# Software pipelining of the routing phase: the next batch's transposes, logits and expert choice overlap the current batch's gather and hidden layer

A Trainium2 kernel in raw Bass, reviewed for correctness before it was run.

## The reference

~~~python
import numpy as np
import jax
import jax.numpy as jnp
def _softmax(x, axis=-1):
    return jax.nn.softmax(x, axis=axis)
def _gelu(x):
    return jax.nn.gelu(x, approximate=True)
def _silu(x):
    return jax.nn.silu(x)
def _sigmoid(x):
    return jax.nn.sigmoid(x)
def _layernorm(x, axis=-1, eps=1e-05):
    m = jnp.mean(x, axis=axis, keepdims=True)
    v = jnp.var(x, axis=axis, keepdims=True)
    return (x - m) / jnp.sqrt(v + eps)
def _scatter_add(tgt, idx, src, axis=0):
    return tgt.at[idx].add(src)
def _segment_sum(src, seg, n):
    return jax.ops.segment_sum(src, seg, n)
kernel_name = 'mk_decoder_postln_d1_seqx_r4_963f48'
def setup_inputs(seed: int=0):
    np.random.seed(seed)
    _w = jnp.asarray
    def _rec_inputs():
        import jax
        import jax.numpy as jnp
        _rk = jax.random.key(seed)
        x = -0.0002928 + 1 * jax.random.normal(jax.random.fold_in(_rk, 1), (4, 1024, 256), jnp.float32)
        _lenS = 1024 - jax.random.randint(jax.random.fold_in(_rk, 7), (4,), 0, max(1, 1024 // 4) + 1, jnp.int32)
        _lenS2 = 64 - jax.random.randint(jax.random.fold_in(_rk, 8), (4,), 0, max(1, 64 // 4) + 1, jnp.int32)
        _ctx_1024P = jax.random.normal(jax.random.fold_in(_rk, 11), (4, 16, 256), jnp.float32)
        _ctx_1024c = jax.random.dirichlet(jax.random.fold_in(_rk, 511), 0.3 * jnp.ones((16,), jnp.float32), (4, 64))
        _ctx_1024t = jnp.einsum('bsk,bkd->bsd', _ctx_1024c, _ctx_1024P)
        _ctx_1024t = _ctx_1024t * jax.lax.rsqrt(jnp.mean(jnp.square(_ctx_1024t)) + 1e-12) * 0.953939
        ctx_1024 = -1.39393e-06 + 0.999914 * (_ctx_1024t + 0.3 * jax.random.normal(jax.random.fold_in(_rk, 611), (4, 64, 256), jnp.float32))
        return (x, ctx_1024)
    x, ctx_1024 = _rec_inputs()
    def _L0_attn_setup():
        import jax, jax.numpy as jnp
        import numpy as np
        DIM = 256
        NUM_HEADS = 16
        HEAD_DIM = DIM // NUM_HEADS
        EPS = 1e-06
        def _apply_rope(q, k):
            B, N, H, D = q.shape
            half = D // 2
            freqs = 1.0 / 2500 ** (jnp.arange(0, half, dtype=jnp.float32) / half)
            t = jnp.arange(N, dtype=jnp.float32)
            freqs = jnp.outer(t, freqs)
            emb = jnp.concatenate([freqs, freqs], axis=-1)
            cos = jnp.cos(emb)[None, :, None, :]
            sin = jnp.sin(emb)[None, :, None, :]
            def rot(x):
                x1, x2 = (x[..., :half], x[..., half:])
                return jnp.concatenate([-x2, x1], axis=-1)
            return (q * cos + rot(q) * sin, k * cos + rot(k) * sin)
        def _rmsnorm(x, scale):
            var = jnp.mean(jnp.square(x.astype(jnp.float32)), axis=-1, keepdims=True)
            return (x * jax.lax.rsqrt(var + EPS) * scale).astype(x.dtype)
        key = jax.random.key(seed)
        ks = jax.random.split(key, 6)
        B, N = (4, 512)
        x = jax.random.normal(ks[0], (B, N, DIM), dtype=jnp.float32)
        lim_qkv = float(np.sqrt(6.0 / (DIM + 3 * DIM)))
        w_qkv = jax.random.uniform(ks[1], (DIM, 3 * DIM), jnp.float32, -lim_qkv, lim_qkv)
        q_scale = jnp.ones((HEAD_DIM,), jnp.float32)
        k_scale = jnp.ones((HEAD_DIM,), jnp.float32)
        lim_p = float(np.sqrt(6.0 / (DIM + DIM)))
        w_proj = jax.random.uniform(ks[2], (DIM, DIM), jnp.float32, -lim_p, lim_p)
        b_proj = jnp.zeros((DIM,), jnp.float32)
        return {'x': x, 'w_qkv': w_qkv, 'q_scale': q_scale, 'k_scale': k_scale, 'w_proj': w_proj, 'b_proj': b_proj}
    _L0_attn_all = _L0_attn_setup()
    _L0_attn_in = {k: v for k, v in _L0_attn_all.items() if k in ('w_qkv', 'q_scale', 'k_scale', 'w_proj', 'b_proj')}
    del _L0_attn_all
    def _L0_xattn_setup():
        import jax, jax.numpy as jnp
        import numpy as np
        DIM = 256
        NUM_HEADS = 16
        HEAD_DIM = DIM // NUM_HEADS
        key = jax.random.key(seed)
        ks = jax.random.split(key, 11)
        B, N, C = (2, 512, DIM)
        s = 1.0 / np.sqrt(C)
        inp = {'q': jax.random.normal(ks[0], (B, N, C), jnp.float32), 'k': jax.random.normal(ks[1], (B, N, C), jnp.float32), 'v': jax.random.normal(ks[2], (B, N, C), jnp.float32), 'Wq': jax.random.normal(ks[3], (C, C), jnp.float32) * s, 'bq': jnp.zeros((C,), jnp.float32), 'Wk': jax.random.normal(ks[4], (C, C), jnp.float32) * s, 'bk': jnp.zeros((C,), jnp.float32), 'Wv': jax.random.normal(ks[5], (C, C), jnp.float32) * s, 'bv': jnp.zeros((C,), jnp.float32), 'Wo': jax.random.normal(ks[6], (C, C), jnp.float32) * s, 'bo': jnp.zeros((C,), jnp.float32)}
        return inp
    _L0_xattn_all = _L0_xattn_setup()
    _L0_xattn_in = {k: v for k, v in _L0_xattn_all.items() if k in ('Wq', 'bq', 'Wk', 'bk', 'Wv', 'bv', 'Wo', 'bo')}
    del _L0_xattn_all
    def _L0_ffn_setup():
        import jax, jax.numpy as jnp
        import numpy as np
        DM, NEXPERTS, SETS, ESIZE = (256, 32, 4, 32)
        B, S = (2, 2048)
        key = jax.random.key(seed)
        ks = jax.random.split(key, 7)
        sc = 0.02
        return {'x': jax.random.normal(ks[0], (B, S, DM), jnp.float32), 'Wc': jax.random.normal(ks[1], (DM, NEXPERTS, SETS), jnp.float32) * sc, 'bc': jax.random.normal(ks[2], (NEXPERTS, SETS), jnp.float32) * sc, 'W1': jax.random.normal(ks[3], (NEXPERTS, SETS, DM, ESIZE), jnp.float32) * sc, 'b1': jax.random.normal(ks[4], (NEXPERTS, SETS, ESIZE), jnp.float32) * sc, 'W2': jax.random.normal(ks[5], (NEXPERTS, SETS, DM, ESIZE), jnp.float32) * sc, 'b2': jax.random.normal(ks[6], (NEXPERTS, SETS, DM), jnp.float32) * sc}
    _L0_ffn_all = _L0_ffn_setup()
    _L0_ffn_in = {k: v for k, v in _L0_ffn_all.items() if k in ('Wc', 'bc', 'W1', 'b1', 'W2', 'b2')}
    del _L0_ffn_all
    return {'x': x, 'ctx_1024': ctx_1024, 'L0_attn_w_qkv': _L0_attn_in['w_qkv'], 'L0_attn_q_scale': _L0_attn_in['q_scale'], 'L0_attn_k_scale': _L0_attn_in['k_scale'], 'L0_attn_w_proj': _L0_attn_in['w_proj'], 'L0_attn_b_proj': _L0_attn_in['b_proj'], 'L0_xattn_Wq': _L0_xattn_in['Wq'], 'L0_xattn_bq': _L0_xattn_in['bq'], 'L0_xattn_Wk': _L0_xattn_in['Wk'], 'L0_xattn_bk': _L0_xattn_in['bk'], 'L0_xattn_Wv': _L0_xattn_in['Wv'], 'L0_xattn_bv': _L0_xattn_in['bv'], 'L0_xattn_Wo': _L0_xattn_in['Wo'], 'L0_xattn_bo': _L0_xattn_in['bo'], 'L0_ffn_Wc': _L0_ffn_in['Wc'], 'L0_ffn_bc': _L0_ffn_in['bc'], 'L0_ffn_W1': _L0_ffn_in['W1'], 'L0_ffn_b1': _L0_ffn_in['b1'], 'L0_ffn_W2': _L0_ffn_in['W2'], 'L0_ffn_b2': _L0_ffn_in['b2']}
def reference(x, ctx_1024, L0_attn_w_qkv, L0_attn_q_scale, L0_attn_k_scale, L0_attn_w_proj, L0_attn_b_proj, L0_xattn_Wq, L0_xattn_bq, L0_xattn_Wk, L0_xattn_bk, L0_xattn_Wv, L0_xattn_bv, L0_xattn_Wo, L0_xattn_bo, L0_ffn_Wc, L0_ffn_bc, L0_ffn_W1, L0_ffn_b1, L0_ffn_W2, L0_ffn_b2):
    import jax
    import jax.numpy as jnp
    def _L0_attn_ref(x, w_qkv, q_scale, k_scale, w_proj, b_proj):
        import jax, jax.numpy as jnp
        import numpy as np
        DIM = 256
        NUM_HEADS = 16
        HEAD_DIM = DIM // NUM_HEADS
        EPS = 1e-06
        def _apply_rope(q, k):
            B, N, H, D = q.shape
            half = D // 2
            freqs = 1.0 / 2500 ** (jnp.arange(0, half, dtype=jnp.float32) / half)
            t = jnp.arange(N, dtype=jnp.float32)
            freqs = jnp.outer(t, freqs)
            emb = jnp.concatenate([freqs, freqs], axis=-1)
            cos = jnp.cos(emb)[None, :, None, :]
            sin = jnp.sin(emb)[None, :, None, :]
            def rot(x):
                x1, x2 = (x[..., :half], x[..., half:])
                return jnp.concatenate([-x2, x1], axis=-1)
            return (q * cos + rot(q) * sin, k * cos + rot(k) * sin)
        def _rmsnorm(x, scale):
            var = jnp.mean(jnp.square(x.astype(jnp.float32)), axis=-1, keepdims=True)
            return (x * jax.lax.rsqrt(var + EPS) * scale).astype(x.dtype)
        B, N, C = x.shape
        qkv = jnp.einsum('bnc,cd->bnd', x, w_qkv).reshape(B, N, 3, NUM_HEADS, HEAD_DIM)
        q, k, v = (qkv[:, :, 0], qkv[:, :, 1], qkv[:, :, 2])
        q = _rmsnorm(q, q_scale)
        k = _rmsnorm(k, k_scale)
        q, k = _apply_rope(q, k)
        q = q.astype(jnp.float32) * HEAD_DIM ** (-0.5)
        k = k.astype(jnp.float32)
        v = v.astype(jnp.float32)
        logits = jnp.einsum('bqhd,bkhd->bhqk', q, k)
        attn = jax.nn.softmax(logits, axis=-1)
        out = jnp.einsum('bhqk,bkhd->bqhd', attn, v).reshape(B, N, C)
        return jnp.einsum('bnc,cd->bnd', out, w_proj) + b_proj
    def _L0_xattn_ref(q, k, v, Wq, bq, Wk, bk, Wv, bv, Wo, bo):
        import jax, jax.numpy as jnp
        import numpy as np
        DIM = 256
        NUM_HEADS = 16
        HEAD_DIM = DIM // NUM_HEADS
        B, Nq, C = q.shape
        Nkv = k.shape[1]
        H, D = (NUM_HEADS, HEAD_DIM)
        qh = (q @ Wq.T + bq).reshape(B, Nq, H, D).transpose(0, 2, 1, 3)
        kh = (k @ Wk.T + bk).reshape(B, Nkv, H, D).transpose(0, 2, 1, 3)
        vh = (v @ Wv.T + bv).reshape(B, Nkv, H, D).transpose(0, 2, 1, 3)
        scale = D ** (-0.5)
        attn = jax.nn.softmax(jnp.einsum('bhqd,bhkd->bhqk', qh, kh) * scale, axis=-1)
        out = jnp.einsum('bhqk,bhkd->bhqd', attn, vh)
        out = out.transpose(0, 2, 1, 3).reshape(B, Nq, C)
        return out @ Wo.T + bo
    def _L0_ffn_ref(x, Wc, bc, W1, b1, W2, b2):
        import jax, jax.numpy as jnp
        import numpy as np
        DM, NEXPERTS, SETS, ESIZE = (256, 32, 4, 32)
        B, S = (2, 2048)
        b, s, d = x.shape
        g = Wc.shape[1]
        grouped = x.reshape(b, s // g, g, d)
        logits = jnp.einsum('bntd,des->bntes', grouped, Wc) + bc
        tie = jnp.linspace(0.0, 1e-06, g, dtype=x.dtype).reshape(-1, 1, 1)
        logits = logits + tie
        perm = (logits == jnp.max(logits, axis=-3, keepdims=True)).astype(x.dtype)
        permuted = jnp.einsum('bntd,bntes->bnesd', grouped, perm)
        inner = jax.nn.relu(jnp.einsum('bnesd,esdf->bnesf', permuted, W1) + b1)
        result_permuted = jnp.einsum('bnesf,esdf->bnesd', inner, W2) + b2
        result = jnp.einsum('bnesd,bntes->bntd', result_permuted, perm)
        return result.reshape(b, s, d)
    x = _layernorm(x + _L0_attn_ref(x, L0_attn_w_qkv, L0_attn_q_scale, L0_attn_k_scale, L0_attn_w_proj, L0_attn_b_proj), axis=-1)
    x = _layernorm(x + _L0_xattn_ref(x, ctx_1024, ctx_1024, L0_xattn_Wq, L0_xattn_bq, L0_xattn_Wk, L0_xattn_bk, L0_xattn_Wv, L0_xattn_bv, L0_xattn_Wo, L0_xattn_bo), axis=-1)
    x = _layernorm(x + _L0_ffn_ref(x, L0_ffn_Wc, L0_ffn_bc, L0_ffn_W1, L0_ffn_b1, L0_ffn_W2, L0_ffn_b2), axis=-1)
    return x
_drawn_inputs = setup_inputs
def setup_inputs(seed=0):
    import zlib
    import numpy as np
    out = dict(_drawn_inputs(seed))
    spreads = {'L0_attn_q_scale': (1.0, 0.6),
     'L0_attn_k_scale': (1.0, 0.6),
     'L0_attn_b_proj': (0.0, 0.1),
     'L0_xattn_bq': (0.0, 0.278),
     'L0_xattn_bk': (0.0, 0.8),
     'L0_xattn_bv': (0.0, 0.1),
     'L0_xattn_bo': (0.0, 0.1)}
    factors = {'L0_ffn_b1': 8.0}
    for name, (base, spread) in spreads.items():
        noise = np.random.default_rng([zlib.crc32(name.encode()), seed]).standard_normal(out[name].shape)
        drawn = base * np.exp(spread * noise) if base else spread * noise
        out[name] = jnp.asarray(drawn.astype(out[name].dtype))
    for name, factor in factors.items():
        out[name] = (out[name] * factor).astype(out[name].dtype)
    return out
~~~

## The kernel before

This version passed the check below.

Parts that the change does not touch are left out, as marked.

~~~python
from contextlib import ExitStack
import concourse.bass as bass
from concourse import mybir
F32 = mybir.dt.float32
BF16 = mybir.dt.bfloat16
I32 = mybir.dt.int32
ACT = mybir.ActivationFunctionType
ALU = mybir.AluOpType
AX = mybir.AxisListType
P = 128
B, N, C = 4, 1024, 256
H, D = 16, 16
KT = N // P
HG = 4
GPB = H // HG
GROUPS = B * GPB
VW = 32
SPLIT = 3
Q_PART = [0, 0, 0, 1, 1, 2]
K_PART = [0, 1, 2, 0, 1, 0]
STACK = D * len(Q_PART)
SHIFT = 2
AHEAD = 6
PAIRS = B * KT // 2
LOOP_PAIRS = PAIRS - AHEAD
RMS_EPS = 1e-6
LN_EPS = 1e-5
SAFE_LOGIT = 60.0
MAGIC = float(0x5F3759DF)
PROBS = 4
QW = N // HG
def wait(eng, sem, value):
    if not (isinstance(value, int) and value <= 0):
        eng.wait_ge(sem, value)
def newton_rsqrt(nc, link, y, t, hv, v):
    bits = y.bitcast(I32)
# ... lines 37 to 43 left out
def attention_phases(nc, io, qk_parts, v_scratch, attn_scratch, shift_scratch):
    with ExitStack() as ctx:
        def sb(name, shape, dt):
            return ctx.enter_context(nc.sbuf_tensor(name, shape, dt))
        def psum(name, shape):
            return ctx.enter_context(nc.psum_tensor(name, shape, F32))
# ... lines 50 to 78 left out
        S = [psum(f"S{n}", [P, N]) for n in range(2)]
        O = psum("O", [P, N])
        X = [psum(f"X{n}", [P, 512]) for n in range(2)]
# ... lines 82 to 97 left out
        ROPE_LINKS = 1 + 2 + 11
        def dve_products(dve, s, link, n, pair):
# ... lines 100 to 108 left out
            link(nc.vector.tensor_tensor(rope_view(rb[:])[:, :, :, half:D], rope_view(raw[:])[:, :, :, 0:half],
                                         table(rope_s, half, D), ALU.mult))
            nc.vector.tensor_tensor(ra[:], ra[:], rb[:], ALU.add).then_inc(s["rotated"], 1)
        def dve_norm(dve, s, link, n):
            dve.wait_ge(s["sq_ready"], n + 1)
# ... lines 114 to 117 left out
            nc.vector.tensor_tensor(qn[:].rearrange("p u (h d) -> p (u h) d", d=D),
                                    ra[:].rearrange("p u (h d) -> p (u h) d", d=D),
                                    rstd[:, :, None].to_broadcast([P, 4 * H, D]), ALU.mult).then_inc(s["qn_ready"], 1)
        def dve_rest(dve, s, n, u, bank, hi_sem, hi_count):
            dve.wait_ge(hi_sem, hi_count)
# ... lines 123 to 130 left out
        def pool_parts(pool, s, n):
            def flat(t):
                return t.rearrange("p c u t -> p (c u t)")
            pool.wait_ge(s["t_taken"], n * 2 + 4)
            nc.gpsimd.tensor_tensor(flat(parts[:, 1]), flat(rest[:]), zeros[:], ALU.add).then_inc(s["mid_ready"], 1)
            pool.wait_ge(s["mid_ready"], n + 1)
            nc.gpsimd.tensor_tensor(flat(parts[:, 2]), flat(rest[:]), flat(parts[:, 1]),
                                    ALU.subtract).then_inc(s["parts_ready"], 1)
        def load_x(eng, s, pair):
            eng.dma_start(xT[:], io["xT"][:, :, bass.ds(pair * 2 * P, 2 * P)]).then_inc(s["x_loaded"], 16)
        def sp_store_v(sp, s, pair):
            sp.dma_start(v_scratch[bass.ds(pair, 1)].rearrange("o u p h w -> p (o u) (h w)"),
# ... lines 143 to 150 left out
        PARTS_WRITTEN = 16 * SPLIT * 2
        def projection_semaphores(stack, tag):
            names = ("x_loaded", "qk_ps", "v_ps", "t_ps", "raw_ready", "sq_ready", "v_ready", "hi_ready",
                     "rotated", "qn_ready", "t_taken", "mid_ready", "parts_ready", "v_written", "parts_written")
            return {n: stack.enter_context(nc.semaphore(f"{tag}_{n}")) for n in names}
# ... lines 156 to 158 left out
        with ExitStack() as stage:
            s = projection_semaphores(stage, "a")
            const_loaded = stage.enter_context(nc.semaphore("const_loaded"))
            tables_loaded = stage.enter_context(nc.semaphore("tables_loaded"))
            table_step = stage.enter_context(nc.semaphore("table_step"))
            rope_step = stage.enter_context(nc.semaphore("a_rope_step"))
            zeros_set = stage.enter_context(nc.semaphore("zeros_set"))
            pad_set = stage.enter_context(nc.semaphore("pad_set"))
            block = stage.enter_context(nc.Block())
            def run_pairs(eng, body):
                with eng.Fori(0, AHEAD - 2) as it:
                    body(it, 2)
# ... lines 171 to 173 left out
            def _(sp):
                sp_credits(sp, s)
                load_x(sp, s, 0)
                sp.dma_start(wqkv[:], io["w_qkv"]).then_inc(const_loaded, 16)
                sp.dma_start(scales[:, 0, :], io["q_scale"].to_broadcast([P, D])).then_inc(tables_loaded, 16)
                sp.dma_start(scales[:, 1, :], io["k_scale"].to_broadcast([P, D])).then_inc(tables_loaded, 16)
                sp.dma_start(cos[:], io["cos"]).then_inc(tables_loaded, 16)
                sp.dma_start(sin[:], io["sin"]).then_inc(tables_loaded, 16)
                sp.dma_start(ident[:], io["ident"]).then_inc(const_loaded, 16)
                sp.wait_ge(s["v_ps"], 2)
                load_x(sp, s, 1)
                sp.wait_ge(s["v_ready"], 4)
                sp_store_v(sp, s, 0)
                def body(it, more):
                    if more:
                        sp.wait_ge(s["v_ready"], it * 2 + 6)
# ... lines 190 to 198 left out
            def _(pe):
# ... lines 200 to 207 left out
                project(0)
                def body(it, more):
                    if more:
                        project(it + 1)
# ... lines 212 to 217 left out
            def _(act):
# ... lines 219 to 221 left out
                def evacuate(pair):
                    for u in range(2):
                        act.wait_ge(s["qk_ps"], pair * 2 + u + 1)
                        if u == 0:
                            act.wait_ge(s["rotated"], pair + 1)
                            wait(act, s["sq_ready"], pair)
                        nc.scalar.copy(raw[:, u, :], S[u][:, 0:512]).then_inc(s["raw_ready"], 1)
                        if u == 0:
                            act.wait_ge(s["v_written"], pair * 16 + 16)
# ... lines 231 to 233 left out
                evacuate(0)
                def body(it, more):
                    if more:
                        evacuate(it + 1)
# ... lines 238 to 245 left out
            def _(dve):
# ... lines 247 to 274 left out
                dve_products(dve, s, linker(0), 0, 0)
                def body(it, more):
                    dve_norm(dve, s, linker(it * ROPE_LINKS + 1), it)
                    if more:
# ... lines 279 to 283 left out
            def _(pool):
                pool.sem_inc(s["parts_ready"], 1)
                nc.gpsimd.memset(zeros[:], 0.0).then_inc(zeros_set, 1)
                pool.wait_ge(zeros_set, 1)
                nc.gpsimd.memset(kst[STACK:P, :, :, :], 1.0).then_inc(zeros_set, 1)
                pool.wait_ge(zeros_set, 2)
                nc.gpsimd.memset(qst[STACK:P, :, :, :], 0.0).then_inc(zeros_set, 1)
                pool.wait_ge(zeros_set, 3)
                pool_square(pool, s, 0)
                def body(it, more):
                    if more:
                        pool_square(pool, s, it + 1)
                    pool_parts(pool, s, it)
                run_pairs(pool, body)
        with ExitStack() as stage:
            s = projection_semaphores(stage, "m")
            def sem(name):
                return stage.enter_context(nc.semaphore(name))
# ... lines 302 to 311 left out
            LOADS = 16 * (2 * len(Q_PART) + 1)
            TILES = HG * KT
            WITH, WITHOUT = LOOP_PAIRS // 2, GROUPS // 2 - 1 - LOOP_PAIRS // 2
            def run_groups(eng, body):
                with eng.Fori(0, WITH) as jj:
                    for par in range(2):
# ... lines 318 to 371 left out
            def _(pe):
# ... lines 373 to 421 left out
                def row_maxima(i, par):
                    with pe.If(general < 1):
# ... lines 424 to 434 left out
                        pe.wait_ge(row_taken, (i + 1) * TILES + 2)
                        pe.transpose(S[0][0:TILES, 0:P], rmax[:], ident[:]).then_inc(rows_turned, 1)
                        pe.wait_ge(shift_loaded, (i + 1) * 16)
                def first_tiles(i, par, previous, projected=False):
                    row_maxima(i, par)
                    pe.wait_ge(stacks_loaded[par], (i // 2) * LOADS + LOADS)
# ... lines 441 to 589 left out
CHUNK = 4
CW = CHUNK * P
CHUNKS = B * N // CW
KC = 64
PAIRH = H // 2
NORM_LINKS = 4 + 11
# ... lines 596 to 608 left out
def cross_attention_phase(nc, io, attn_scratch, x_all, w1):
    with ExitStack() as ctx:
        def sb(name, shape, dt=F32):
            return ctx.enter_context(nc.sbuf_tensor(name, shape, dt))
        def psum(name, shape):
            return ctx.enter_context(nc.psum_tensor(name, shape, F32))
        def sem(name):
            return ctx.enter_context(nc.semaphore(name))
# ... lines 617 to 648 left out
        W = [psum(f"W{n}", [P, 2 * 512]) for n in range(2)]
        SS = [psum(f"SS{n}", [P, 2 * 512]) for n in range(2)]
# ... lines 651 to 659 left out
        max_ready, w1_loaded = sem("max_ready"), sem("w1_loaded")
        def run_chunks(eng, body):
            body(-2, True, False, False, False)
            body(-1, True, True, False, False)
# ... lines 664 to 669 left out
        PREP_DVE = 2 + B
# ... lines 671 to 819 left out
        def _(act):
# ... lines 821 to 835 left out
            def body(c, a, b, m, l):
                if m:
                    expo(c, 0)
                if l:
                    act.wait_ge(full["V"], c)
                    wait(act, full["O"], c - 1)
                    nc.scalar.copy(oT[:].rearrange("p c t -> p (c t)"), W[1][:]).then_inc(taken["V"], 1)
                if b:
                    act.wait_ge(full["x1T"], c + 2)
                    wait(act, full["q"], c + 1)
                    nc.scalar.copy(x1T[:].rearrange("p c t -> p (c t)"), W[0][:]).then_inc(taken["x1T"], 1)
                if m:
                    expo(c, 1)
                if a:
                    act.wait_ge(full["aT"], c + 3)
                    wait(act, full["proj"], c + 2)
                    nc.scalar.copy(aT[:].rearrange("p c t -> p (c t)"), W[1][:]).then_inc(taken["aT"], 1)
                if m:
                    expo(c, 2)
# ... lines 855 to 874 left out
                if l:
                    for t in range(CHUNK):
                        ins = scaled(1, t, x_all[:, bass.ds((c - 1) * CHUNK + t, 1), :].rearrange("p o c -> p (o c)"), y2)
                    ins.then_inc(x2_ready, 1)
            run_chunks(act, body)
        @block.vector
        def _(dve):
            dve.wait_ge(context_loaded, 16 * 9)
            for m in range(2):
                dve.wait_ge(full["prep"], m + 1)
                nc.vector.tensor_scalar(kT[:, m].rearrange("p b k -> p (b k)"), W[m][:, 0:B * KC],
                                        cols[:, 1, m:m + 1], None, ALU.add).then_inc(taken["prep"], 1)
            for b in range(B):
                dve.wait_ge(full["prep"], 3 + b)
                nc.vector.tensor_tensor(vrow[:, b], W[b % 2][:, 0:C], rows["bv"][:], ALU.add) \
                    .then_inc(dve_step, 1)
                dve.wait_ge(dve_step, b + 1)
                nc.vector.tensor_tensor(vbd_all[:, b], vrow[:, b].rearrange("p (h d) -> p h d", d=2 * D),
                                        half_mask[:, None, :].to_broadcast([P, PAIRH, 2 * D]), ALU.mult) \
                    .then_inc(taken["prep"], 1)
            for b in range(B):
                for m in range(2):
                    ins = nc.vector.tensor_tensor(kbd[:, b, m],
                                                  kT[:, m, b, None, :].to_broadcast([P, P // D, KC]),
                                                  head_mask[:, :, None].to_broadcast([P, P // D, KC]), ALU.mult)
            ins.then_inc(k_ready, 1)
            def norm(first, last, start):
# ... lines 902 to 914 left out
            def sums(c, t):
                dve.wait_ge(exp_done, c * CHUNK + t + 1)
                nc.vector.tensor_reduce(total[:, t % 2, :], pr[:, t % 2, :].rearrange("p (h k) -> p h k", k=KC),
                                        AX.X, ALU.add).then_inc(total_ready, 1)
                dve.wait_ge(total_ready, c * CHUNK + t + 1)
                wait(dve, normalised, c * CHUNK + t - 1)
                nc.vector.reciprocal(rden[:, t % 2, :], total[:, t % 2, :]).then_inc(rden_ready, 1)
            def add_x(y, bank, k):
                return nc.vector.tensor_tensor(y[:], bank[:].rearrange("p (t c) -> p t c", c=C),
                                               x_all[:, bass.ds(k * CHUNK, CHUNK), :], ALU.add)
            def body(c, a, b, m, l):
                if m:
# ... lines 927 to 950 left out
            def attend(c, t):
                dve.wait_ge(full["S"], c * CHUNK + t + 1)
                s = SS[t % 2][:].rearrange("p (h k) -> p h k", k=KC)
                nc.vector.tensor_reduce(mx[:, t % 2, :], s, AX.X, ALU.max).then_inc(max_ready, 1)
                dve.wait_ge(max_ready, c * CHUNK + t + 1)
                wait(dve, exp_done, c * CHUNK + t - 1)
                nc.vector.tensor_tensor(z[:, t % 2, :].rearrange("p (h k) -> p h k", k=KC), s,
                                        mx[:, t % 2, :, None].to_broadcast([P, H, KC]), ALU.subtract) \
                    .then_inc(z_ready, 1)
            run_chunks(dve, body)
        @block.gpsimd
        def _(pool):
            pool.wait_ge(weights_loaded, 16 * 5)
            pool.wait_ge(x_first_in, 16)
            for k in range(CHUNKS):
                if k == 1:
                    pool.wait_ge(x_rest_in, 16)
                x = x_all[:, k * CHUNK:(k + 1) * CHUNK, :]
                nc.gpsimd.tensor_tensor(x, x, rows["b_proj"][:, None, :].to_broadcast([P, CHUNK, C]), ALU.add) \
                    .then_inc(proj_bias_added, 1)
            def body(c, a, b, m, l):
                if b:
                    pool.wait_ge(x1_ready, c + 2)
                    nc.gpsimd.tensor_tensor(x_all[:, bass.ds((c + 1) * CHUNK, CHUNK), :], x1[:],
                                            rows["bo"][:, None, :].to_broadcast([P, CHUNK, C]), ALU.add) \
                        .then_inc(out_bias_added, 1)
                if m:
                    for t in range(CHUNK):
                        pool.wait_ge(rden_ready, c * CHUNK + t + 1)
                        wait(pool, full["pT"], c * CHUNK + t - 1)
                        nc.gpsimd.tensor_tensor(pn[:, t % 2, :].rearrange("p (h k) -> p h k", k=KC),
                                                pr[:, t % 2, :].rearrange("p (h k) -> p h k", k=KC),
                                                rden[:, t % 2, :, None].to_broadcast([P, H, KC]), ALU.mult) \
                            .then_inc(normalised, 1)
            run_chunks(pool, body)
GT = 32
ES = 128
F = 32
QUADS = ES // 4
GB = N // GT
GALL = B * GB
HALF_C = C // 2
def route_phase(nc, io, x_all, w1, perm_all, inner):
    with ExitStack() as ctx:
        def sb(name, shape, dt=F32):
            return ctx.enter_context(nc.sbuf_tensor(name, shape, dt))
        def sem(name):
            return ctx.enter_context(nc.semaphore(name))
        ident, identb = sb("ident3", [P, P]), sb("ident3b", [P, P], BF16)
        w1 = w1[:].rearrange("p (c e f) -> p c e f", c=2, f=F)
        wc = sb("wc", [P, 2, ES])
        b1 = sb("b1", [P, QUADS])
        bc = sb("bc", [P, 1])
        tie = sb("tie", [P, GT])
        xs = sb("xs", [P, KT, C])
        xT = sb("xT3", [P, 2, N])
        lg = sb("lg", [P, N])
        gmax = sb("gmax", [P, GB])
        permT = sb("permT", [P, N], BF16)
        perm = sb("perm", [P, KT, ES], BF16)
        xp = sb("xp", [P, SPLIT, KT, C], BF16)
        taken_x = sb("taken_x", [P, 2, ES, GB])
        banks = [ctx.enter_context(nc.psum_tensor(f"R{n}", [P, 512], F32)) for n in range(8)]
        loaded = sem("loaded3")
        xs_ready, turned, xT_ready, logits_done = sem("xs_ready"), sem("turned"), sem("xT_ready"), sem("logits_done")
        lg_step, perm_ready, perm_turned, perm_out = sem("lg_step"), sem("perm_ready"), sem("perm_turned"), sem("perm_out")
        hi_ready, rest_ready, mid_ready, lo_ready = sem("hi3"), sem("rest3"), sem("mid3"), sem("lo3")
        gathered, got_act, got_dve = sem("gathered"), sem("got_act"), sem("got_dve")
        hidden_done, hidden_out = sem("hidden_done"), sem("hidden_out")
        zeros_set, perm_kept = sem("zeros_set3"), sem("perm_kept")
        block = ctx.enter_context(nc.Block())
        @block.sync
        def _(sp):
            for dst, src in ((ident[:], io["ident"]), (wc[:], io["Wc"]), (b1[:], io["b1"]), (bc[:], io["bc"]),
                             (tie[:], io["tie"].to_broadcast([P, GT]))):
                sp.dma_start(dst, src).then_inc(loaded, 16)
        @block.gpsimd
        def _(pool):
            nc.gpsimd.memset(inner[:], 0.0).then_inc(zeros_set, 1)
            pool.sem_inc(lo_ready, 1)
            with pool.Fori(0, B) as b:
                pool.wait_ge(rest_ready, b + 1)
                nc.gpsimd.tensor_tensor(xp[:, 2], xs[:], xp[:, 1], ALU.subtract).then_inc(lo_ready, 1)
        @block.tensor
        def _(pe):
            pe.wait_ge(loaded, 16 * 5)
            with pe.Fori(0, B) as b:
                pe.wait_ge(xs_ready, b + 1)
                for ci in range(2):
                    for half in range(2):
                        for t in range(4):
                            mm = pe.transpose(banks[ci * 2 + half][:, t * P:(t + 1) * P],
                                              xs[:, half * 4 + t, ci * P:(ci + 1) * P], ident[:])
                mm.then_inc(turned, 1)
                pe.wait_ge(xT_ready, b + 1)
                for half in range(2):
                    for ci in range(2):
                        mm = pe.matmul(banks[4 + half][:], wc[:, ci, :], xT[:, ci, half * 512:(half + 1) * 512],
                                       start=(ci == 0), stop=(ci == 1))
                mm.then_inc(logits_done, 1)
                pe.wait_ge(perm_ready, b + 1)
                for t in range(KT):
                    mm = pe.transpose(banks[6][:].bitcast(BF16)[:, t * ES:(t + 1) * ES],
                                      permT[:, t * P:(t + 1) * P], identb[:])
                mm.then_inc(perm_turned, 1)
                pe.wait_ge(perm_out, b + 1)
                pe.wait_ge(lo_ready, b + 2)
                for k in range(KT // 2):
                    if k >= 2:
                        pe.wait_ge(got_act, b * (KT // 2) + k - 1)
                        pe.wait_ge(got_dve, b * (KT // 2) + k - 1)
                    for t in range(2):
                        for ci in range(2):
                            for part in range(SPLIT):
                                for g in range(4):
                                    mm = pe.matmul(banks[(k % 2) * 4 + g][:, (t * 2 + ci) * ES:(t * 2 + ci + 1) * ES],
                                                   xp[g * GT:(g + 1) * GT, part, 2 * k + t, ci * P:(ci + 1) * P],
                                                   perm[g * GT:(g + 1) * GT, 2 * k + t, :],
                                                   start=(part == 0), stop=(part == SPLIT - 1))
                    mm.then_inc(gathered, 1)
                pe.wait_ge(got_act, (b + 1) * (KT // 2))
                pe.wait_ge(got_dve, (b + 1) * (KT // 2))
                for q in range(QUADS):
                    for ci in range(2):
                        for j in range(4):
                            mm = pe.matmul(banks[q // 16][j * F:(j + 1) * F, (q % 16) * GB:(q % 16 + 1) * GB],
                                           w1[:, ci, 4 * q + j, :], taken_x[:, ci, 4 * q + j, :],
                                           start=(ci == 0), stop=(ci == 1))
                mm.then_inc(hidden_done, 1)
        def gather_out(copy, k, g):
            src = banks[(k % 2) * 4 + g][:].rearrange("p (t c e) -> p t c e", t=2, c=2)
            for ci in range(2):
                ins = copy(taken_x[:, ci].rearrange("p e (t g) -> p t e g", g=4)[:, 2 * k:2 * k + 2, :, g],
                           src[:, :, ci, :])
            return ins
        @block.scalar
        def _(act):
            with act.Fori(0, B) as b:
                act.wait_ge(turned, b + 1)
                for ci in range(2):
                    for half in range(2):
                        ins = nc.scalar.copy(xT[:, ci, half * 512:(half + 1) * 512], banks[ci * 2 + half][:])
                ins.then_inc(xT_ready, 1)
                nc.scalar.copy(xp[:, 0], xs[:]).then_inc(hi_ready, 1)
                act.wait_ge(mid_ready, b + 1)
                nc.scalar.copy(xp[:, 1], xs[:]).then_inc(rest_ready, 1)
                act.wait_ge(perm_turned, b + 1)
                nc.scalar.copy(perm[:].rearrange("p t e -> p (t e)"), banks[6][:].bitcast(BF16)).then_inc(perm_out, 1)
                for k in range(KT // 2):
                    act.wait_ge(gathered, b * (KT // 2) + k + 1)
                    for g in range(2):
                        ins = gather_out(nc.scalar.copy, k, g)
                    ins.then_inc(got_act, 1)
        @block.vector
        def _(dve):
            dve.wait_ge(loaded, 16 * 5)
            nc.vector.tensor_copy(identb[:], ident[:])
            dve.wait_ge(zeros_set, 1)
            with dve.Fori(0, B) as b:
                dve.wait_ge(lo_ready, b + 1)
                nc.vector.tensor_copy(xs[:], x_all[:, bass.ds(b * KT, KT), :]).then_inc(xs_ready, 1)
                dve.wait_ge(hi_ready, b + 1)
                nc.vector.tensor_tensor(xs[:], xs[:], xp[:, 0], ALU.subtract).then_inc(mid_ready, 1)
                dve.wait_ge(logits_done, b + 1)
                for half in range(2):
                    ins = nc.vector.scalar_tensor_tensor(
                        out=lg[:, half * 512:(half + 1) * 512].rearrange("p (g t) -> p g t", t=GT),
                        in0=banks[4 + half][:].rearrange("p (g t) -> p g t", t=GT), scalar=bc[:, 0:1],
                        in1=tie[:, None, :].to_broadcast([P, GB // 2, GT]), op0=ALU.add, op1=ALU.add)
                ins.then_inc(lg_step, 1)
                dve.wait_ge(lg_step, b * 3 + 1)
                by_group = lg[:].rearrange("p (g t) -> p g t", t=GT)
                nc.vector.tensor_reduce(gmax[:], by_group, AX.X, ALU.max).then_inc(lg_step, 1)
                dve.wait_ge(lg_step, b * 3 + 2)
                nc.vector.tensor_tensor(permT[:].rearrange("p (g t) -> p g t", t=GT), by_group,
                                        gmax[:, :, None].to_broadcast([P, GB, GT]), ALU.is_equal) \
                    .then_inc(perm_ready, 1)
                dve.wait_ge(perm_ready, b + 1)
                nc.vector.tensor_copy(perm_all[:, bass.ds(b * N, N)], permT[:]).then_inc(perm_kept, 1)
                for k in range(KT // 2):
                    dve.wait_ge(gathered, b * (KT // 2) + k + 1)
                    for g in range(2, 4):
                        ins = gather_out(nc.vector.tensor_copy, k, g)
                    ins.then_inc(got_dve, 1)
                dve.wait_ge(hidden_done, b + 1)
                for half in range(2):
                    ins = nc.vector.tensor_tensor(
                        lg[:, half * 512:(half + 1) * 512].rearrange("p (q g) -> p q g", g=GB),
                        banks[half][:].rearrange("p (q g) -> p q g", g=GB),
                        b1[:, half * 16:(half + 1) * 16, None].to_broadcast([P, 16, GB]), ALU.add)
                ins.then_inc(lg_step, 1)
                dve.wait_ge(lg_step, b * 3 + 3)
                for j in range(4):
                    ins = nc.vector.tensor_scalar(
                        inner[j * F:(j + 1) * F, :, j, bass.ds(b * GB, GB)],
                        lg[j * F:(j + 1) * F, :].rearrange("p (q g) -> p q g", g=GB), 0.0, None, ALU.max)
                ins.then_inc(hidden_out, 1)
                dve.wait_ge(hidden_out, b + 1)
def combine_phase(nc, io, x_all, w1, perm_all, inner, out):
    with ExitStack() as ctx:
        def sb(name, shape, dt=F32):
            return ctx.enter_context(nc.sbuf_tensor(name, shape, dt))
        def sem(name):
            return ctx.enter_context(nc.semaphore(name))
        ident = sb("ident4", [P, P])
        w2 = w1[:, 0:QUADS * HALF_C].rearrange("p (q d) -> p q d", d=HALF_C)
        permf = w1[:, QUADS * HALF_C:QUADS * HALF_C + B * N]
        b2 = sb("b2", [ES, HALF_C])
        res = sb("res", [P, GALL, ES])
        resT = sb("resT", [P, 2, 4, HALF_C])
        LAST = 4
        LT = B * KT // LAST
        stats = sb("stats4", [P, LAST, LT, 6])
        mv = sb("mv4", [P, LAST, LT, 2])
        var, ln_t, ln_h, ln_r, ln_m = (sb(n, [P, LAST, LT]) for n in ("var4", "ln_t4", "ln_h4", "ln_r4", "ln_m4"))
        factors = sem("factors4")
        outer_banks = [ctx.enter_context(nc.psum_tensor(f"E{n}", [P, 512], F32)) for n in range(4)]
        turn_banks = [ctx.enter_context(nc.psum_tensor(f"T{n}", [P, 512], F32)) for n in range(2)]
        sum_banks = [ctx.enter_context(nc.psum_tensor(f"Y{n}", [P, 512], F32)) for n in range(2)]
        loaded, w2_loaded = sem("loaded4"), sem("w2_loaded")
        outer_done, out_act, out_dve = sem("outer_done"), sem("out_act"), sem("out_dve")
        rows_turned, rows_act, rows_dve = sem("rows_turned4"), sem("rows_act"), sem("rows_dve")
        summed, added = sem("summed"), sem("added")
        permf_ready, ln_step, normed, stored = sem("permf_ready"), sem("ln_step"), sem("normed"), sem("stored")
        block = ctx.enter_context(nc.Block())
        TILES = B * KT
        @block.sync
        def _(sp):
            sp.dma_start(ident[:], io["ident"]).then_inc(loaded, 16)
            with sp.Fori(0, 2) as c:
                sp.wait_ge(summed, c * (TILES // 4) + 1)
                sp.dma_start(w2, io["W2T"][:, bass.ds(c, 1)].rearrange("p o q d -> p (o q) d")) \
                    .then_inc(w2_loaded, 16)
                sp.dma_start(b2[:], io["b2"][:, bass.ds(c, 1)].rearrange("e o d -> e (o d)")).then_inc(w2_loaded, 16)
            for k in range(CHUNKS):
                sp.wait_ge(normed, k + 1)
                sp.dma_start(out[:, k * CHUNK:(k + 1) * CHUNK], x_all[:, k * CHUNK:(k + 1) * CHUNK]) \
# ... lines 1188 to 1190 left out
        def _(pe):
            pe.sem_inc(summed, 1)
            pe.wait_ge(loaded, 16)
            pe.wait_ge(permf_ready, 1)
            with pe.Fori(0, 2) as c:
                pe.wait_ge(w2_loaded, c * 32 + 32)
                for q in range(QUADS):
                    if q >= 4:
                        pe.wait_ge((out_act, out_dve)[q % 2], c * (QUADS // 2) + q // 2 - 1)
                    pe.matmul(outer_banks[q % 4][:], w2[:, q, :], inner[:, q].rearrange("p j g -> p (j g)"),
                              start=True, stop=True).then_inc(outer_done, 1)
                pe.wait_ge(out_act, (c + 1) * (QUADS // 2))
                pe.wait_ge(out_dve, (c + 1) * (QUADS // 2))
                def combine(k):
                    pe.wait_ge((rows_act, rows_dve)[k % 2], c * (TILES // 2) + k // 2 + 1)
                    y = sum_banks[(k // 4) % 2]
                    if k % 4 == 0 and k >= 8:
                        pe.wait_ge(added, c * (TILES // 4) + k // 4 - 1)
                    for first in (True, False):
                        for g in range(4):
                            mm = pe.matmul(y[g * GT:(g + 1) * GT, (k % 4) * HALF_C:(k % 4 + 1) * HALF_C],
                                           permf[:, k * P + g * GT:k * P + (g + 1) * GT],
                                           b2[:] if first else resT[:, k % 2, g, :],
                                           start=first, stop=not first)
                    if k % 4 == 3:
                        mm.then_inc(summed, 1)
                for k in range(TILES):
                    if k >= 2:
                        pe.wait_ge((rows_act, rows_dve)[k % 2], c * (TILES // 2) + k // 2)
                    for g in range(4):
                        mm = pe.transpose(turn_banks[k % 2][:, g * HALF_C:(g + 1) * HALF_C],
                                          res[:, 4 * k + g, :], ident[:])
                    mm.then_inc(rows_turned, 1)
                    if k >= 1:
                        combine(k - 1)
                combine(TILES - 1)
                pe.wait_ge(added, (c + 1) * (TILES // 4))
        def experts_out(copy, q):
            return copy(res[:, :, 4 * q:4 * q + 4].rearrange("p g j -> p j g"),
                        outer_banks[q % 4][:].rearrange("p (j g) -> p j g", j=4))
        def evacuate(eng, copy, c, which, out_sem, rows_sem, extra):
            for q in range(which, QUADS, 2):
                eng.wait_ge(outer_done, c * QUADS + q + 1)
                experts_out(copy, q).then_inc(out_sem, 1)
            for k in range(which, TILES, 2):
                eng.wait_ge(rows_turned, c * TILES + k + 1)
                copy(resT[:, k % 2].rearrange("p g d -> p (g d)"), turn_banks[k % 2][:]).then_inc(rows_sem, 1)
                extra(c, k)
        @block.scalar
        def _(act):
            with act.Fori(0, 2) as c:
                evacuate(act, nc.scalar.copy, c, 0, out_act, rows_act, lambda c, k: None)
            for k in range(LAST):
                act.wait_ge(factors, k + 1)
# ... lines 1245 to 1250 left out
        def _(dve):
            nc.vector.tensor_copy(permf, perm_all[:]).then_inc(permf_ready, 1)
            def add(c, k4):
                dve.wait_ge(summed, c * (TILES // 4) + k4 + 2)
                x = x_all[:, k4 * 4:k4 * 4 + 4, bass.ds(c * HALF_C, HALF_C)]
                nc.vector.tensor_tensor(x, sum_banks[k4 % 2][:].rearrange("p (t d) -> p t d", d=HALF_C), x,
                                        ALU.add).then_inc(added, 1)
            with dve.Fori(0, 2) as c:
                evacuate(dve, nc.vector.tensor_copy, c, 1, out_dve, rows_dve,
                         lambda c, k: add(c, k // 4 - 1) if k % 4 == 1 and k > 4 else None)
                add(c, TILES // 4 - 1)
            n = [0]
            def link(ins):
# ... lines 1264 to 1270 left out
def program(nc, io, out):
    qk_parts = nc.dram_tensor("qk_parts", [SPLIT, 2, B, C, N], BF16, kind="Internal").ap()
    v_scratch = nc.dram_tensor("v_scratch", [PAIRS, 2, P, H, VW], F32, kind="Internal").ap()
    attn_scratch = nc.dram_tensor("attn_scratch", [GROUPS, KT, P, HG * D], F32, kind="Internal").ap()
    shift_scratch = nc.dram_tensor("shift_scratch", [SHIFT, HG * N], BF16, kind="Internal").ap()
    attention_phases(nc, io, qk_parts, v_scratch, attn_scratch, shift_scratch)
    with nc.sbuf_tensor("x_all", [P, B * KT, C], F32) as x_all:
        with nc.sbuf_tensor("w1", [P, 2 * ES * F], F32) as w1:
            cross_attention_phase(nc, io, attn_scratch, x_all, w1)
            with nc.sbuf_tensor("perm_all", [P, B * N], BF16) as perm_all, \
                    nc.sbuf_tensor("inner", [P, QUADS, 4, GALL], F32) as inner:
                route_phase(nc, io, x_all, w1, perm_all, inner)
                combine_phase(nc, io, x_all, w1, perm_all, inner, out)
def kernel(**inputs):
    import numpy as np
    import concourse.bacc as bacc
    from concourse.bass_utils import run_bass_kernel_spmd as run
    a = {k: np.asarray(v) for k, v in inputs.items()}
    half = D // 2
# ... lines 1290 to 1292 left out
    def by_tile(t):
        return np.ascontiguousarray(np.tile(t.reshape(KT, P, D).transpose(1, 0, 2), (1, B, 1)))
# ... lines 1295 to 1299 left out
    arrays = {
# ... lines 1301 to 1303 left out
        "k_scale": a["L0_attn_k_scale"].reshape(1, D),
        "ident": np.eye(P, dtype=np.float32),
        "cos": by_tile(np.cos(angle).astype(np.float32)),
        "sin": by_tile(np.sin(angle).astype(np.float32) * sign),
# ... lines 1308 to 1313 left out
        "bias_cols": np.stack([a["L0_xattn_bq"].reshape(2, P).T, a["L0_xattn_bk"].reshape(2, P).T], 1),
        "head_mask": (np.arange(P)[:, None] // D == np.arange(P // D)[None]).astype(np.float32),
        "half_mask": (np.arange(P)[:, None] // KC == np.arange(2 * D)[None] // D).astype(np.float32),
        "Wc": by_half(a["L0_ffn_Wc"].reshape(C, ES)),
# ... lines 1318 to 1328 left out
    for name, array in arrays.items():
        feed["in_" + name] = np.ascontiguousarray(array)
        handles[name] = nc.dram_tensor("in_" + name, array.shape, F32, kind="ExternalInput").ap()
    out = nc.dram_tensor("out_0", [P, B * KT, C], F32, kind="ExternalOutput").ap()
# ... lines 1333 to 1336 left out
~~~

## The change

The routing phase used to run each batch from start to end, so the engines waited for one another at every step. The change splits each engine's work into named steps and starts batch `b + 1`'s copy, transpose, logits and choice while batch `b` is still being gathered and put through the first expert layer. The hidden layer moves to PSUM banks 6 and 7 in two halves with its own `hidden` buffer. The choice is written straight into `perm_all`, which drops `permT` and one copy.

~~~diff
--- before.py
+++ after.py
@@ -1004,10 +1004,10 @@
         tie = sb("tie", [P, GT])
         xs = sb("xs", [P, KT, C])
         xT = sb("xT3", [P, 2, N])
         lg = sb("lg", [P, N])
+        hidden = sb("hidden", [P, N // 2])
         gmax = sb("gmax", [P, GB])
-        permT = sb("permT", [P, N], BF16)
         perm = sb("perm", [P, KT, ES], BF16)
         xp = sb("xp", [P, SPLIT, KT, C], BF16)
         taken_x = sb("taken_x", [P, 2, ES, GB])
         banks = [ctx.enter_context(nc.psum_tensor(f"R{n}", [P, 512], F32)) for n in range(8)]
@@ -1015,10 +1015,14 @@
         xs_ready, turned, xT_ready, logits_done = sem("xs_ready"), sem("turned"), sem("xT_ready"), sem("logits_done")
         lg_step, perm_ready, perm_turned, perm_out = sem("lg_step"), sem("perm_ready"), sem("perm_turned"), sem("perm_out")
         hi_ready, rest_ready, mid_ready, lo_ready = sem("hi3"), sem("rest3"), sem("mid3"), sem("lo3")
         gathered, got_act, got_dve = sem("gathered"), sem("got_act"), sem("got_dve")
-        hidden_done, hidden_out = sem("hidden_done"), sem("hidden_out")
-        zeros_set, perm_kept = sem("zeros_set3"), sem("perm_kept")
+        hidden_done, hidden_taken, hidden_out = sem("hidden_done"), sem("hidden_taken"), sem("hidden_out")
+        zeros_set = sem("zeros_set3")
+        def run_batches(eng, body):
+            with eng.Fori(0, B - 1) as b:
+                body(b, True)
+            body(B - 1, False)
         block = ctx.enter_context(nc.Block())
         @block.sync
         def _(sp):
             for dst, src in ((ident[:], io["ident"]), (wc[:], io["Wc"]), (b1[:], io["b1"]), (bc[:], io["bc"]),
@@ -1032,34 +1036,50 @@
                 pool.wait_ge(rest_ready, b + 1)
                 nc.gpsimd.tensor_tensor(xp[:, 2], xs[:], xp[:, 1], ALU.subtract).then_inc(lo_ready, 1)
         @block.tensor
         def _(pe):
-            pe.wait_ge(loaded, 16 * 5)
-            with pe.Fori(0, B) as b:
+            def turn_x(b):
                 pe.wait_ge(xs_ready, b + 1)
                 for ci in range(2):
                     for half in range(2):
                         for t in range(4):
                             mm = pe.transpose(banks[ci * 2 + half][:, t * P:(t + 1) * P],
                                               xs[:, half * 4 + t, ci * P:(ci + 1) * P], ident[:])
                 mm.then_inc(turned, 1)
+            def logits(b):
                 pe.wait_ge(xT_ready, b + 1)
                 for half in range(2):
                     for ci in range(2):
                         mm = pe.matmul(banks[4 + half][:], wc[:, ci, :], xT[:, ci, half * 512:(half + 1) * 512],
                                        start=(ci == 0), stop=(ci == 1))
                 mm.then_inc(logits_done, 1)
+            def turn_perm(b):
                 pe.wait_ge(perm_ready, b + 1)
                 for t in range(KT):
-                    mm = pe.transpose(banks[6][:].bitcast(BF16)[:, t * ES:(t + 1) * ES],
-                                      permT[:, t * P:(t + 1) * P], identb[:])
+                    mm = pe.transpose(banks[0][:].bitcast(BF16)[:, t * ES:(t + 1) * ES],
+                                      perm_all[:, bass.ds(b * N + t * P, P)], identb[:])
                 mm.then_inc(perm_turned, 1)
+            def hidden_layer(b, half):
+                for q in range(half * 16, half * 16 + 16):
+                    for ci in range(2):
+                        for j in range(4):
+                            mm = pe.matmul(banks[6 + half][j * F:(j + 1) * F, (q % 16) * GB:(q % 16 + 1) * GB],
+                                           w1[:, ci, 4 * q + j, :], taken_x[:, ci, 4 * q + j, :],
+                                           start=(ci == 0), stop=(ci == 1))
+                mm.then_inc(hidden_done, 1)
+            pe.wait_ge(loaded, 16 * 5)
+            turn_x(0)
+            logits(0)
+            turn_perm(0)
+            def body(b, more):
                 pe.wait_ge(perm_out, b + 1)
                 pe.wait_ge(lo_ready, b + 2)
                 for k in range(KT // 2):
                     if k >= 2:
                         pe.wait_ge(got_act, b * (KT // 2) + k - 1)
                         pe.wait_ge(got_dve, b * (KT // 2) + k - 1)
+                    elif k == 1:
+                        pe.wait_ge(hidden_taken, b * 2 + 2)
                     for t in range(2):
                         for ci in range(2):
                             for part in range(SPLIT):
                                 for g in range(4):
@@ -1067,26 +1087,30 @@
                                                    xp[g * GT:(g + 1) * GT, part, 2 * k + t, ci * P:(ci + 1) * P],
                                                    perm[g * GT:(g + 1) * GT, 2 * k + t, :],
                                                    start=(part == 0), stop=(part == SPLIT - 1))
                     mm.then_inc(gathered, 1)
+                if more:
+                    pe.wait_ge(got_act, b * (KT // 2) + KT // 2 - 1)
+                    pe.wait_ge(got_dve, b * (KT // 2) + KT // 2 - 1)
+                    turn_x(b + 1)
                 pe.wait_ge(got_act, (b + 1) * (KT // 2))
                 pe.wait_ge(got_dve, (b + 1) * (KT // 2))
-                for q in range(QUADS):
-                    for ci in range(2):
-                        for j in range(4):
-                            mm = pe.matmul(banks[q // 16][j * F:(j + 1) * F, (q % 16) * GB:(q % 16 + 1) * GB],
-                                           w1[:, ci, 4 * q + j, :], taken_x[:, ci, 4 * q + j, :],
-                                           start=(ci == 0), stop=(ci == 1))
-                mm.then_inc(hidden_done, 1)
+                hidden_layer(b, 0)
+                if more:
+                    logits(b + 1)
+                hidden_layer(b, 1)
+                if more:
+                    turn_perm(b + 1)
+            run_batches(pe, body)
         def gather_out(copy, k, g):
             src = banks[(k % 2) * 4 + g][:].rearrange("p (t c e) -> p t c e", t=2, c=2)
             for ci in range(2):
                 ins = copy(taken_x[:, ci].rearrange("p e (t g) -> p t e g", g=4)[:, 2 * k:2 * k + 2, :, g],
                            src[:, :, ci, :])
             return ins
         @block.scalar
         def _(act):
-            with act.Fori(0, B) as b:
+            def route(b):
                 act.wait_ge(turned, b + 1)
                 for ci in range(2):
                     for half in range(2):
                         ins = nc.scalar.copy(xT[:, ci, half * 512:(half + 1) * 512], banks[ci * 2 + half][:])
@@ -1094,59 +1118,78 @@
                 nc.scalar.copy(xp[:, 0], xs[:]).then_inc(hi_ready, 1)
                 act.wait_ge(mid_ready, b + 1)
                 nc.scalar.copy(xp[:, 1], xs[:]).then_inc(rest_ready, 1)
                 act.wait_ge(perm_turned, b + 1)
-                nc.scalar.copy(perm[:].rearrange("p t e -> p (t e)"), banks[6][:].bitcast(BF16)).then_inc(perm_out, 1)
+                nc.scalar.copy(perm[:].rearrange("p t e -> p (t e)"), banks[0][:].bitcast(BF16)).then_inc(perm_out, 1)
+            route(0)
+            def body(b, more):
                 for k in range(KT // 2):
                     act.wait_ge(gathered, b * (KT // 2) + k + 1)
                     for g in range(2):
                         ins = gather_out(nc.scalar.copy, k, g)
                     ins.then_inc(got_act, 1)
+                if more:
+                    route(b + 1)
+            run_batches(act, body)
         @block.vector
         def _(dve):
-            dve.wait_ge(loaded, 16 * 5)
-            nc.vector.tensor_copy(identb[:], ident[:])
-            dve.wait_ge(zeros_set, 1)
-            with dve.Fori(0, B) as b:
+            def copy_x(b):
                 dve.wait_ge(lo_ready, b + 1)
                 nc.vector.tensor_copy(xs[:], x_all[:, bass.ds(b * KT, KT), :]).then_inc(xs_ready, 1)
+            def rest(b):
                 dve.wait_ge(hi_ready, b + 1)
                 nc.vector.tensor_tensor(xs[:], xs[:], xp[:, 0], ALU.subtract).then_inc(mid_ready, 1)
+            def choose(b):
                 dve.wait_ge(logits_done, b + 1)
                 for half in range(2):
                     ins = nc.vector.scalar_tensor_tensor(
                         out=lg[:, half * 512:(half + 1) * 512].rearrange("p (g t) -> p g t", t=GT),
                         in0=banks[4 + half][:].rearrange("p (g t) -> p g t", t=GT), scalar=bc[:, 0:1],
                         in1=tie[:, None, :].to_broadcast([P, GB // 2, GT]), op0=ALU.add, op1=ALU.add)
                 ins.then_inc(lg_step, 1)
-                dve.wait_ge(lg_step, b * 3 + 1)
+                dve.wait_ge(lg_step, b * 2 + 1)
                 by_group = lg[:].rearrange("p (g t) -> p g t", t=GT)
                 nc.vector.tensor_reduce(gmax[:], by_group, AX.X, ALU.max).then_inc(lg_step, 1)
-                dve.wait_ge(lg_step, b * 3 + 2)
-                nc.vector.tensor_tensor(permT[:].rearrange("p (g t) -> p g t", t=GT), by_group,
+                dve.wait_ge(lg_step, b * 2 + 2)
+                nc.vector.tensor_tensor(perm_all[:, bass.ds(b * N, N)].rearrange("p (g t) -> p g t", t=GT), by_group,
                                         gmax[:, :, None].to_broadcast([P, GB, GT]), ALU.is_equal) \
                     .then_inc(perm_ready, 1)
-                dve.wait_ge(perm_ready, b + 1)
-                nc.vector.tensor_copy(perm_all[:, bass.ds(b * N, N)], permT[:]).then_inc(perm_kept, 1)
+            def bias_and_relu(b, half):
+                dve.wait_ge(hidden_done, b * 2 + half + 1)
+                nc.vector.tensor_tensor(
+                    hidden[:].rearrange("p (q g) -> p q g", g=GB),
+                    banks[6 + half][:].rearrange("p (q g) -> p q g", g=GB),
+                    b1[:, half * 16:(half + 1) * 16, None].to_broadcast([P, 16, GB]), ALU.add) \
+                    .then_inc(hidden_taken, 1)
+                dve.wait_ge(hidden_taken, b * 2 + half + 3)
+                for j in range(4):
+                    ins = nc.vector.tensor_scalar(
+                        inner[j * F:(j + 1) * F, half * 16:(half + 1) * 16, j, bass.ds(b * GB, GB)],
+                        hidden[j * F:(j + 1) * F, :].rearrange("p (q g) -> p q g", g=GB), 0.0, None, ALU.max)
+                ins.then_inc(hidden_out, 1)
+                dve.wait_ge(hidden_out, b * 2 + half + 1)
+            dve.sem_inc(hidden_taken, 2)
+            dve.wait_ge(loaded, 16 * 5)
+            copy_x(0)
+            nc.vector.tensor_copy(identb[:], ident[:])
+            rest(0)
+            choose(0)
+            dve.wait_ge(zeros_set, 1)
+            def body(b, more):
+                if more:
+                    copy_x(b + 1)
                 for k in range(KT // 2):
                     dve.wait_ge(gathered, b * (KT // 2) + k + 1)
                     for g in range(2, 4):
                         ins = gather_out(nc.vector.tensor_copy, k, g)
                     ins.then_inc(got_dve, 1)
-                dve.wait_ge(hidden_done, b + 1)
-                for half in range(2):
-                    ins = nc.vector.tensor_tensor(
-                        lg[:, half * 512:(half + 1) * 512].rearrange("p (q g) -> p q g", g=GB),
-                        banks[half][:].rearrange("p (q g) -> p q g", g=GB),
-                        b1[:, half * 16:(half + 1) * 16, None].to_broadcast([P, 16, GB]), ALU.add)
-                ins.then_inc(lg_step, 1)
-                dve.wait_ge(lg_step, b * 3 + 3)
-                for j in range(4):
-                    ins = nc.vector.tensor_scalar(
-                        inner[j * F:(j + 1) * F, :, j, bass.ds(b * GB, GB)],
-                        lg[j * F:(j + 1) * F, :].rearrange("p (q g) -> p q g", g=GB), 0.0, None, ALU.max)
-                ins.then_inc(hidden_out, 1)
-                dve.wait_ge(hidden_out, b + 1)
+                if more:
+                    rest(b + 1)
+                bias_and_relu(b, 0)
+                if more:
+                    choose(b + 1)
+                bias_and_relu(b, 1)
+            run_batches(dve, body)
 def combine_phase(nc, io, x_all, w1, perm_all, inner, out):
     with ExitStack() as ctx:
         def sb(name, shape, dt=F32):
             return ctx.enter_context(nc.sbuf_tensor(name, shape, dt))
~~~

## The check

The check is the build for the chip, then a run in the instruction-level simulator with its race detector on. The run must end, and the outputs must be finite and agree with the reference within bounds. The ways it can end:

A. it passes
B. a data race: two accesses to the same memory (SBUF, PSUM or DRAM) that nothing orders, a PSUM bank conflict among them
C. a semaphore race: a wait that different increments can meet, or an increment or clear that is not ordered with a wait and can change what the wait sees
D. deadlock or hang: instructions wait on each other for ever, whether the build finds the cycle, the simulator stops, or the run times out
E. NaN or inf turns up in an output or on the way
F. wrong values: finite, but they differ from the reference by more than the check allows
G. a read of memory that was never written or still holds another tile's data, or an access out of bounds
H. the build refuses the kernel: no space, an operand or instruction that the hardware rules do not allow, or a check of the builder such as low-precision accumulation
I. the chip stops the program with an error

## The review, before the run

**PSUM banks (most at risk, since their roles were permuted).**
- Gather `k` uses banks 0-3 for even `k` and banks 4-7 for odd `k`.
- `turn_x(b + 1)` overwrites banks 0-3 after both `got_act` and `got_dve` reach `4b+3`, so `k = 0, 1, 2` are evacuated. Only `k = 3`, in banks 4-7, can still be in flight.
- `hidden_layer(b, 0)` in bank 6 and `logits(b + 1)` in banks 4-5 follow the waits for `4(b+1)`, so `k = 3` is out.
- `turn_perm(b + 1)` reuses bank 0. ScalarE's last read of it precedes `xT_ready`, which `logits(b + 1)` has already waited for.
- The next `k = 0` waits for `perm_out`, so the bf16 contents of bank 0 have been read.
- The next `k = 1` needs banks 4-5 free and banks 6-7 free. Banks 4-5 are free because `perm_ready` follows both reads in `choose`. Banks 6-7 are covered by `pe.wait_ge(hidden_taken, b * 2 + 2)`.
- Engines that run at the same time use different banks: VectorE reads 6 while PE writes 4, 5 or 7, and ScalarE reads 0-3 while PE writes 6.

**`hidden_taken` count.**
- It starts at 2 through `dve.sem_inc(hidden_taken, 2)`. After `(b, half)` it is `2b + half + 3`, exactly VectorE's own wait.
- PE's wait is 2 for batch 0 (the credit alone) and 4 for batch 1, after both halves of batch 0. It cannot run ahead, because the next increment needs PE to pass this wait.
- All increments come from VectorE, the pattern `lo_ready` already uses on the Pool engine.

**Other counts.**
- `lg_step` is now two per batch, and its waits are `2b+1` and `2b+2`.
- `hidden_done` and `hidden_out` rise by two per batch, with waits `2b+half+1`.
- `lo_ready` ends at 5, and PE's last wait is 5.
- The calls for batch 0 before the loop plus three loop trips give four copies, routes and choices, matching Pool's four trips.

**`xs`, moved earlier.** `copy_x(b + 1)` waits for `lo_ready >= b+2`. Pool's subtraction follows `rest_ready`, which follows ScalarE's reads, `mid_ready` and `turned`. Every reader of batch `b` is done. `rest(b + 1)` waits for `hi_ready`, which follows `turned`, so the transpose has finished reading.

**`xp`, `perm`, `xT`, `taken_x`.** ScalarE enters `route(b + 1)` only after `gathered` reaches `4b+4`, so no gather matmul still reads `xp` or `perm`. Pool's write of `xp[:, 2]` inherits this through `rest_ready`. `taken_x` is rewritten only after the next `gathered`, which PE issues after `hidden_layer(b, 1)`.

**`lg`, `gmax`, `hidden` on VectorE.** The explicit `perm_ready` wait is gone. The chain `perm_ready`, `perm_turned`, `perm_out`, `gathered` still orders the old reads before `choose(b + 1)`. `hidden` is closed by the waits on `hidden_taken` and `hidden_out`.

**Deadlock.** VectorE runs copy, gathers, rest, bias 0, choose, bias 1. PE runs gathers, turn, hidden 0, logits, hidden 1, turn_perm. `rest` needs `turn_x(b + 1)`, which needs only `k <= 2` evacuated. Bias 0 needs hidden 0, choose needs logits, and `turn_perm` needs choose. Each wait looks back to something already issued, so there is no cycle.

**Initialisation and shapes.** `inner` is zeroed before any write, because `zeros_set` is waited for before the first body. `identb` is written before `perm_ready`, in VectorE order, as the old code also relied on. `hidden` is 512 wide, 16 by 32, and each half fills its whole bank.

**Space.** `hidden` takes 2 KiB per partition and `permT` gave back 2 KiB. The semaphore count is unchanged.

**Numerics.** The arithmetic is unchanged. Each accumulation pair in a quadrant still closes before the next `start`, which matters because a start clears the written bits of the whole bank in that quadrant (the Trainium skill, "PSUM — Partial Sum Buffer").

**Least trusted place.** `perm_all[:, bass.ds(b * N + t * P, P)]` is now a PE operand with a register-held start, where `permT` was static. The largest end is 3·1024 + 896 + 128 = 4096, the tensor's width, and the elements are aligned. Only the builder's acceptance rests on something not shown.

Chances: A 88%, B 4%, C 2%, D 2%, E 0.5%, F 1%, G 0.5%, H 1.5%, I 0.5%.

Forecast: A

## The result

The version passed the check.

## Why

The pass is known from the run. The reasons below are read from the code. No version with a wait left out is shown, so every slip named here is not run.

**Banks 0-3, gather to transpose.** Gather `k = 2` fills banks 0-3. Before `turn_x(b + 1)`, PE waits for `b * (KT // 2) + KT // 2 - 1`, which is `4b + 3`, on both `got_act` and `got_dve`. That means `k = 0, 1, 2` have been copied out. Gather `k = 3` sits in banks 4-7, so its copying may overlap the transposes. A count of `4b + 2` would let PE overwrite `k = 2` while it is being read.

**Banks 4-7, gather to hidden layer and logits.** The two waits for `(b + 1) * (KT // 2)` stand before `hidden_layer(b, 0)`, so `k = 3` is out. VectorE then reads bank 6 while PE writes 4, 5 or 7.

**Bank 7, hidden layer to the next gather.** On VectorE, `choose(b + 1)` comes before `bias_and_relu(b, 1)`. So `perm_ready`, which PE waits for in `turn_perm(b + 1)`, shows that banks 4, 5 and 6 have been read, but says nothing of bank 7. Only `pe.wait_ge(hidden_taken, b * 2 + 2)` keeps gather `k = 1` of the next batch off bank 7. Without it, PE's write and VectorE's read would be unordered.

**The credit.** `dve.sem_inc(hidden_taken, 2)` lets batch 0 pass the wait for 2. Batch `b` adds two, giving `2b + 4`, which is what batch `b + 1` asks for. Without the credit, PE would stop at `k = 1` of batch 0. VectorE would stop at its wait for the second `gathered`, which comes before its first `hidden_taken` increment.

**`xs`, `xp`, `perm`.** `copy_x(b + 1)` waits for `lo_ready` at `b + 2`, which Pool gives after its last read of `xs` for batch `b`. That read follows ScalarE's, VectorE's and PE's through `rest_ready`, `mid_ready` and `turned`. ScalarE enters `route(b + 1)` after `gathered` reaches `4b + 4`, so no gather still reads `xp` or `perm`.

**Order on VectorE.** `copy_x(b + 1)` stands before the gathers and `rest(b + 1)` after them. `rest` needs `hi_ready`, which needs `turn_x(b + 1)`, which needs three of VectorE's `got_dve` increments. With `rest` placed before the gathers, VectorE would wait for something that depends on its own later instructions.

**Choice written into `perm_all`.** Each batch has its own 1024 columns, so dropping `permT` removes a reused buffer. The largest end of PE's read is 3·1024 + 896 + 128 = 4096, the tensor's width.

**`hidden`.** The two halves share 512 columns. The waits on `hidden_taken` (`2b + half + 3`) and `hidden_out` (`2b + half + 1`) order each write, its read and the next write.

The evidence does not settle whether the overlap saves time, since no timing is shown. It also does not show how much margin any single wait carries.

## On a chip

The Trainium skill's PSUM page says two engines in one bank and quadrant at once raise an error on the chip, and here the waits on engine-attached increments keep them apart. `identb` is written by VectorE with no increment of its own, and PE relies on later VectorE increments to know it is there, as the earlier version did; several VectorE instructions and waits lie between. No run on a chip is shown.

## The review in hindsight

The forecast was right. The deciding step was going through the eight banks under their new roles with real counts, above all that `4b+3` leaves only `k = 3` in flight, and that `hidden_taken` runs 2, 4, 6, 8 at PE's waits.

Two places were thinner than they looked. The review says banks 6-7 "are covered by `pe.wait_ge(hidden_taken, b * 2 + 2)`". Bank 6 is already ordered by `perm_ready`, because `bias_and_relu(b, 0)` precedes `choose(b + 1)`; the wait is indispensable for bank 7 alone. Saying so would have shown why the wait cannot be dropped as redundant.

The paragraph headed with `xT` never gives its reason: `logits(b)` is its only reader and precedes that batch's gathers in PE order, so `gathered` covers it too. The named least trusted place, the register-held start of the PE operand, was a fair doubt that the printed code could not close; the build closed it.

## What to carry to other kernels

When a loop is software-pipelined, redo the table of banks by step for two neighbouring batches, and for each reuse find the last read by each engine and the wait, on the next writer's engine, that covers it. An increment from an engine vouches for no more than what that engine did, and had waited for, before it, so moving a step past another can take one buffer out of an old guarantee while leaving its neighbour covered. For each step moved ahead, check also that its wait does not depend on increments the same engine makes later. Where a credit opens the first trip, count it into every later wait.
